# A change to a kernel

A Trainium2 kernel in raw Bass. Each change is traced through the code before it is run; then its result is given, and at the end why.

## The inputs

From the reference program:

~~~python
kernel_name = 'mk_gnn_preln_d4_gnn_r8_a6dd3f'
~~~

The reference program's inputs, by name, type and shape:

~~~text
x: float32 [6250, 64]
src: int32 [200000]
dst: int32 [200000]
edge_attr_16: float32 [200000, 16]
edge_attr_32: float32 [200000, 32]
L0_gnn_W_msg: float32 [2, 144, 128]
L0_gnn_b_msg: float32 [2, 128]
L0_gnn_W_ih: float32 [2, 192, 128]
L0_gnn_W_hh: float32 [2, 192, 64]
L0_gnn_b_ih: float32 [2, 192]
L0_gnn_b_hh: float32 [2, 192]
L1_gnn_W1: float32 [64, 128]
L1_gnn_b1: float32 [128]
L1_gnn_W2: float32 [128, 64]
L1_gnn_b2: float32 [64]
L2_gnn_W_l: float32 [64, 64]
L2_gnn_b_l: float32 [64]
L2_gnn_W_r: float32 [64, 64]
L2_gnn_W_e: float32 [16, 64]
L2_gnn_b_e: float32 [64]
L3_gnn_W1: float32 [64, 160]
L3_gnn_b1: float32 [64]
L3_gnn_W2: float32 [64, 64]
L3_gnn_b2: float32 [64]
L3_gnn_w_ih: float32 [192, 64]
L3_gnn_w_hh: float32 [192, 64]
L3_gnn_b_ih: float32 [192]
L3_gnn_b_hh: float32 [192]
~~~

## The kernel

This version passes the check below. Parts that the changes do not touch are left out, as marked.

~~~python
import concourse.bass as bass
from concourse import mybir
from contextlib import ExitStack
P = 128
N = 6250
E = 200000
H = 64
F16, F32 = 16, 32
NT = -(-N // P)
TB = 4
NB = -(-NT // TB)
NTP = NB * TB
# ... lines 13 to 48 left out
CHB = CH + 5
# ... lines 50 to 55 left out
HX = H + 2 + E16W
# ... lines 57 to 69 left out
def gnn(nc, D, out):
    with ExitStack() as ctx:
# ... lines 72 to 75 left out
        def sem(name):
            return ctx.enter_context(nc.semaphore(name))
# ... lines 78 to 87 left out
        amat = [a.bitcast(f8).rearrange("p (s d) -> p s d", d=P) for a in amat_w]
# ... lines 89 to 134 left out
        W = {k: sb("sb_" + k, list(a.shape)) for k, a in D.items() if k[0] == "w"}
        scr = sb("scr", [P, 3 * CHP])
        hsp = [a.bitcast(bf16).rearrange("p (t f) -> p t f", f=3 * H) for a in (scr[:, 0:NT * 3 * H // 2], hsp_odd)]
# ... lines 138 to 144 left out
        VR = 4
# ... lines 146 to 233 left out
        msg_h = msg_w.bitcast(bf16).rearrange("p (q n k f w) -> p q n k f w", q=DEEP, k=3, f=H, w=2)[:, :, :, :, :, 1]
        net_used = [0]
        def net_part():
            net_used[0] += DEEP * GC * P // 2
            assert net_used[0] <= TC
            return arena[:, net_used[0] - DEEP * GC * P // 2:net_used[0]]
        masks = net_part().bitcast(bf16).rearrange("p (q d j) -> p q d j", q=DEEP, j=GC)
        onehotT = net_part().bitcast(bf16).rearrange("p (q e) -> p q e", q=DEEP)
        dst_rows = net_part().bitcast(bf16).rearrange("p (q e) -> p q e", q=DEEP)
        e32t = net_part()[0:2 * F32, :].rearrange("p (q e) -> p q e", q=DEEP)
        drel = sb("drel", [P, 4, GC], i16)
        gath_w = late_part(GC * 3 * H // 2)
        gath = parts3(gath_w)
        qblk = gath_w[:, 0:TB * H].rearrange("p (n f) -> p n f", f=H)
        qsp = hsp[1]
        hstage = late_part3(TB, HX)
        hT = late_part(TB * P)[0:HX, :]
        uT_odd = aT
        hT_odd = late[0:HX, 0:TB * P]
        rz = late_part3(TB, 2 * H)
        rest0 = late_part3(TB, H)
        rest1 = late_part3(TB, H)
        ps_all = ps("ps_all", [P, 8, 512])
        ps_front = ps_all[:, 0:3, :]
        ps_back = ps_all[:, 3:6, :]
        ps_flat = ps_all[:, :, :].rearrange("p b c -> p (b c)")
        ps_sums = ps_flat[:, 0:NT * SLOT].rearrange("p (t c) -> p t c", c=SLOT)[:, :, 0:3 * E16W]
        ps_zz = ps_front[:, 0:2, :]
        ps_t = ps_front[:, 2, :]
        ps_a = ps_back[:, 0, :]
        ps_m = ps_back[:, 1, :]
        ps_acc = ps_back[:, 2, :]
        ps_z = [ps_zz[:, 0, :], ps_zz[:, 1, :]]
        ps_g_odd = ps_zz[:, :, :].rearrange("p b (c f) -> p (b c) f", f=256)
        ps_g = ps_all[:, 6:8, :].rearrange("p b (c f) -> p (b c) f", f=256)
        ps_d = ps_all[:, 6:8, :]
        ps_pq = ps_acc[:, :].rearrange("p (n f) -> p n f", f=2 * H)
        edge_z = [z[:, :, 0:2 * 3 * H].rearrange("p b (c k f) -> p b c k f", c=2, k=3) for z in (ps_front, ps_back)]
        bank_w = [ps_z[0], ps_z[1], ps_t, ps_a]
        bank_c = [ps_t, ps_a, ps_m]
        FIRST = 4 * 512
        bank_d = [ps_flat[:, FIRST + b * 512:FIRST + b * 512 + 3 * HW] for b in range(2)]
        table = nc.dram_tensor("table", (NT * P, 3 * H), bf16).ap()
        ptable = nc.dram_tensor("ptable", (NT * P, H), f32).ap()
        a_dram = nc.dram_tensor("a_dram", (NT, P, TC // 4), f32).ap()
        low_dram = nc.dram_tensor("low_dram", (CHP * P,), bf16).ap()
        dst_dram = nc.dram_tensor("dst_dram", (P, CHP // 2), f32).ap()
        itiles_dram = nc.dram_tensor("itiles_dram", (P, P * SC // 2), f32).ap()
        vis_dram = nc.dram_tensor("vis_dram", (1, VW * 6 + GL), f32).ap()
        sums_dram = nc.dram_tensor("sums_dram", (P, NT * HW), f32).ap()
        s_x = sem("s_x")
        s_load = sem("s_load")
        s_cst = sem("s_cst")
        s_cum = sem("s_cum")
        s_rel = sem("s_rel")
        s_mask = sem("s_mask")
        s_ones = sem("s_ones")
        s_cumd = sem("s_cumd")
        s_mm = sem("s_mm")
        s_dst = sem("s_dst")
        s_edge = sem("s_edge")
        s_zero = sem("s_zero")
        s_bnd = sem("s_bnd")
        s_bndf = sem("s_bndf")
        s_tab = sem("s_tab")
        s_wsem = sem("s_wsem")
        s_keys = sem("s_keys")
        s_woh = [sem(f"s_woh{i}") for i in range(GS)]
        s_win = sem("s_win")
        s_winf = [sem(f"s_winf{i}") for i in range(GF)]
        s_at = [sem("s_at0"), sem("s_at1")]
        s_ast = [sem("s_ast0"), sem("s_ast1")]
        s_atf = [sem("s_atf0"), sem("s_atf1")]
        s_build = sem("s_build")
        s_al = [sem(f"s_al{j}") for j in range(4)]
        s_alf = [sem(f"s_alf{j}") for j in range(4)]
        s_or = sem("s_or")
        s_d = sem("s_d")
        s_df = sem("s_df")
# ... lines 313 to 318 stand in the diff
        s_pool = sem("s_pool")
        s_sq = sem("s_sq")
        s_sqd = sem("s_sqd")
        s_oh = sem("s_oh")
        s_ohT = sem("s_ohT")
        s_seg = [sem(f"s_seg{b}") for b in range(TH)]
        s_e16 = sem("s_e16")
        s_e3 = sem("s_e3")
        s_e2 = sem("s_e2")
        s_st = sem("s_st")
        s_last = sem("s_last")
        s_lg = sem("s_lg")
        s_lgd = sem("s_lgd")
        s_hrdy = sem("s_hrdy")
        s_tw = sem("s_tw")
        s_twd = sem("s_twd")
        s_idx = sem("s_idx")
        s_g = [sem(f"s_g{j}") for j in range(GC)]
        s_gf = [sem(f"s_gf{b}") for b in range(TH)]
        s_acc = sem("s_acc")
        s_accf = sem("s_accf")
        s_et = [sem(f"s_et{q}") for q in range(DEEP)]
        s_db = [sem(f"s_db{q}") for q in range(DEEP)]
        s_sg = sem("s_sg")
        s_done = sem("s_done")
        s_vt = sem("s_vt")
        s_cols = sem("s_cols")
        s_ge = sem("s_ge")
        s_rows = sem("s_rows")
        s_dl = sem("s_dl")
        s_low = sem("s_low")
        s_lowd = sem("s_lowd")
        s_row = [sem(f"s_row{r}") for r in range(RING)]
        s_land = sem("s_land")
        s_free = sem("s_free")
        s_y = sem("s_y")
        s_z = sem("s_z")
        s_r1 = sem("s_r1")
        s_rl = sem("s_rl")
        s_aux = sem("s_aux")
        s_park = sem("s_park")
        s_side = sem("s_side")
        s_xl = sem("s_xl")
        s_dn = sem("s_dn")
        s_red = sem("s_red")
        s_dfr = sem("s_dfr")
        s_so = sem("s_so")
        s_sof = sem("s_sof")
        s_sl = sem("s_sl")
        s_wc = sem("s_wc")
        s_wcd = sem("s_wcd")
        s_stg = sem("s_stg")
        s_tp = sem("s_tp")
        s_stgf = sem("s_stgf")
        s_uT = sem("s_uT")
        s_hT = sem("s_hT")
        s_a = sem("s_a")
        s_aT = sem("s_aT")
        s_gt = sem("s_gt")
        s_gtf = sem("s_gtf")
        s_rz = sem("s_rz")
        s_rzf = sem("s_rzf")
        s_cd = sem("s_cd")
        s_cdd = sem("s_cdd")
        s_th = sem("s_th")
        s_hb = sem("s_hb")
        s_qf = sem("s_qf")
        s_hst = sem("s_hst")
        s_pq = sem("s_pq")
        s_pt = sem("s_pt")
        s_out = sem("s_out")
        def upper(a):
            return a.bitcast(bf16).rearrange("p n (f w) -> p n f w", w=2)[:, :, :, 1]
        def bc(ap2, n):
            return ap2.unsqueeze(2).broadcast_to([ap2.shape[0], ap2.shape[1], n])
        def first_chunk(eng, lo, g, size=GC, last=CH + GC - 1):
            return nc.s_assert_within(eng.snap(lo + g * size), 0, last, skip_runtime_bounds_check_because=
                                      "the last group starts at or below this chunk")
        def visits(eng, block, first, last):
            lim = [(0, PAD_C), (0, PAD_C), (0, NT - 1), (0, NT - 1), (1, NG), (0, PAD_C)]
            _, vals = nc.values_load_multi_w_load_instructions(
                visit_tab[0:1, ds(block, 1), first:last, :].rearrange("o b a w -> o (b a w)"), engines=[eng.engine],
# ... lines 401 to 411 left out
        def all_visits(eng, first, last, visit):
            for n, regs in enumerate(visits(eng, 0, first, last)):
                visit(n, n, *regs)
            with eng.Fori(1, NV // 4 - 1) as i:
                for m, regs in enumerate(visits(eng, i, first, last)):
                    visit(None, m, *regs)
            for n0 in (NV // 4 * 4 - 4, NV // 4 * 4):
                for m, regs in enumerate(visits(eng, n0 // 4, first, last)):
# ... lines 420 to 446 left out
        def _(sp):
# ... lines 448 to 491 left out
            with sp.Fori(1, NT // 2) as i:
# ... lines 493 to 503 left out
            def dense():
                with sp.Fori(0, NT // 4) as i:
# ... lines 506 to 515 left out
            def write_table(k):
                sp.dma_start(table.rearrange("(t p) f -> p t f", p=P), hsp[k % 2][:, :, :]).then_inc(s_tw, 16)
# ... lines 518 to 559 left out
            with sp.Fori(1, NG // RING) as i:
# ... lines 561 to 570 left out
        def _(pool):
            pool.memset(vcol_h[:, 0:1], 1.0)
            pool.iota(pcol_i[:, :], [[0, 1]], base=0, channel_multiplier=1)
            pool.iota(cidx_i, [[1, CHP]], base=1, channel_multiplier=0).then_inc(s_cst, 1)
            for s in (s_gtf, s_rzf, s_accf, s_df, s_dfr, s_sof, *s_gf, *s_seg, *s_woh, *s_winf, *s_atf, *s_alf, s_qf):
                pool.sem_inc(s, 1)
            for s in (s_df, s_dfr, s_sof):
                pool.sem_inc(s, 1)
            pool.memset(ident[:, :], 0.0).then_inc(s_pool, 1)
            pool.wait_ge(s_pool, 1)
            pool.sem_inc(s_pool, -1)
            pool.affine_select(out=ident[:, :], in_=ident[:, :], compare_op=ALU.not_equal, fill=1.0,
                               base=0, pattern=[[-1, P]], channel_multiplier=1)
            pool.memset(ident_h[:, :], 0.0).then_inc(s_pool, 1)
            pool.wait_ge(s_pool, 1)
            pool.sem_inc(s_pool, -1)
            pool.affine_select(out=ident_h[:, :], in_=ident_h[:, :], compare_op=ALU.not_equal, fill=1.0,
                               base=0, pattern=[[-1, P]], channel_multiplier=1)
            pool.memset(later[:, :], 0.0).then_inc(s_pool, 1)
            pool.wait_ge(s_pool, 1)
            pool.sem_inc(s_pool, -1)
            pool.affine_select(out=later[:, :], in_=later[:, :], compare_op=ALU.is_ge, fill=-1.0,
                               base=0, pattern=[[1, P]], channel_multiplier=-1)
            pool.memset(ones_sq[:, :], 1.0)
            pool.memset(zeros[:, :], 0.0)
            pool.memset(zrow_h[:, :], 0.0)
            pool.memset(ones_c[:, :], 1.0).then_inc(s_ones, 1)
            pool.memset(flag[:, :], 0)
            pool.memset(deg[:, :], 0.0).then_inc(s_zero, 1)
            pool.wait_ge(s_tab, 1)
            pool.sem_inc(s_tab, -1)
            pool.wait_ge(s_e16, 16)
            for n in range(NV):
                pool.wait_ge(s_e2, n + 1)
                pool.tensor_tensor(eparts[:, n % VR, 2, :, :], eparts[:, n % VR, 1, :, :], eparts_h[:, n % VR, 1, :, :],
                                   ALU.subtract).then_inc(s_e3, 1)
            pool.wait_ge(s_last, 1)
            pool.sem_inc(s_last, -1)
            for t in range(NT):
                pool.indirect_dma_start(last_rows[:, t, :], None, D["e16"],
                                        bass.IndirectOffsetOnAxis(ap=last_i[:, t:t + 1], axis=0)).then_inc(s_lg, 16)
            pool.wait_ge(s_lg, 16 * NT)
            pool.sem_inc(s_lgd, 1)
            def spread():
                pool.wait_ge(s_twd, 1)
                pool.sem_inc(s_twd, -1)
                with pool.Fori(0, NT) as t:
                    lo, ng = load_range(pool, t)
                    with pool.Fori(0, ng) as g:
                        c = first_chunk(pool, lo, g)
                        for b in range(TH):
                            pool.wait_ge(s_gf[b], 1)
                            pool.sem_inc(s_gf[b], -1)
                            pool.tensor_copy(idx_st[:, 2 * b:2 * b + 2], src_i[:, ds(c + 2 * b, 2)]).then_inc(s_idx, 1)
                            pool.wait_ge(s_idx, 1)
                            pool.sem_inc(s_idx, -1)
                            for j in (2 * b, 2 * b + 1):
                                pool.indirect_dma_start(
                                    gath[:, j, :], None, table,
                                    bass.IndirectOffsetOnAxis(ap=idx_st[:, j:j + 1], axis=0)).then_inc(s_g[j], 16)
            pool.wait_ge(s_flag, 1)
            pool.sem_inc(s_flag, -1)
            big = pool.value_load(flag[0:1, 0:1], min_val=0, max_val=1)
            def after(ins):
                ins.then_inc(s_pool, 1)
                pool.wait_ge(s_pool, 1)
                pool.sem_inc(s_pool, -1)
            def split_block(parts, n):
                pool.wait_ge(s_hb, 1)
                pool.sem_inc(s_hb, -1)
                r0, r1 = rest0[:, 0:n, :], rest1[:, 0:n, :]
                after(pool.tensor_copy(r0, qblk[:, 0:n, :]))
                pool.sem_inc(s_qf, 1)
                after(pool.tensor_copy(parts[:, :, 0:H], r0))
                after(pool.tensor_tensor(r1, r0, parts[:, :, 0:H], ALU.subtract))
                after(pool.tensor_copy(parts[:, :, H:2 * H], r1))
                after(pool.tensor_tensor(r0, r1, parts[:, :, H:2 * H], ALU.subtract))
                after(pool.tensor_copy(parts[:, :, 2 * H:3 * H], r0))
            def split_blocks(k):
# ... lines 650 to 655 stand in the diff
                if k < 4:
                    pool.sem_inc(s_hrdy, 1)
            pool.wait_ge(s_side, 80)
            for k in range(5):
                with pool.If(big):
                    spread()
                split_blocks(k)
            pool.wait_ge(s_twd, 1)
            pool.sem_inc(s_twd, -1)
            pool.sem_inc(s_free, RING)
            for g in range(NG):
                pool.wait_ge(s_free, 1)
                pool.sem_inc(s_free, -1)
                for j in range(GC):
                    pool.indirect_dma_start(
                        grow[:, g % RING, j, :], None, ptable,
                        bass.IndirectOffsetOnAxis(ap=src_i[:, g * GC + j:g * GC + j + 1], axis=0)).then_inc(s_row[g % RING], 16)
        @block.scalar
        def _(act):
            def norm():
                act.wait_ge(s_sq, 1)
                act.sem_inc(s_sq, -1)
                act.activation(norm_sq, norm_c, ACT.Square).then_inc(s_sqd, 1)
                act.wait_ge(s_sq, 1)
                act.sem_inc(s_sq, -1)
                act.activation(rstd[:, :], rstd[:, :], ACT.Sqrt).then_inc(s_sqd, 1)
            def copy_uT(to=uT):
                act.wait_ge(s_tp, 1)
                act.sem_inc(s_tp, -1)
                act.sem_inc(s_stgf, 1)
                act.copy(to[:, :], ps_t[:, :]).then_inc(s_uT, 1)
            def copy_hT(to=hT):
                act.copy(to[:, :], ps_m[0:HX, :]).then_inc(s_hT, 1)
            def sigmoid(g):
                act.wait_ge(s_gt, 1)
                act.sem_inc(s_gt, -1)
                act.wait_ge(s_rzf, 1)
                act.sem_inc(s_rzf, -1)
                act.activation(rz[:, :, :], g[:, :, H:3 * H], ACT.Sigmoid).then_inc(s_rz, 1)
            def gates(g):
                sigmoid(g)
                tanh()
            def tanh():
                act.wait_ge(s_cd, 1)
                act.sem_inc(s_cd, -1)
                act.activation(cand[:, :, :], cand[:, :, :], ACT.Tanh).then_inc(s_th, 1)
            def gru():
                act.preload_act_table(ACT.Sigmoid)
                def turned(b):
                    copy_uT((uT, uT_odd)[b % 2])
                    copy_hT((hT, hT_odd)[b % 2])
                turned(0)
                turned(1)
                for b in range(NB):
                    sigmoid((ps_g, ps_g_odd)[b % 2])
                    if b + 2 < NB:
                        turned(b + 2)
                    tanh()
            def split(parts, rows, rest, scale=1.0):
                for i in range(len(SPLIT)):
                    t0, t1 = SPLIT[i]
                    if i == 0:
                        act.wait_ge(s_sp1, 1)
                        act.sem_inc(s_sp1, -1)
                    act.activation(parts[:, t0:t1, 0:H], rows[:, t0:t1, :], ACT.Copy, scale=scale).then_inc(s_sp2, 1)
                for p in (1, 2):
                    for t0, t1 in SPLIT:
                        act.wait_ge(s_sp1, 1)
                        act.sem_inc(s_sp1, -1)
                        act.activation(parts[:, t0:t1, p * HW:p * HW + H], rest[:, t0:t1, :],
                                       ACT.Copy).then_inc(s_sp2, 1)
            act.preload_act_table(ACT.Copy)
            act.wait_ge(s_tab, 1)
            act.sem_inc(s_tab, -1)
            act.wait_ge(s_e16, 16)
            def features(n, c, t):
                if n >= VR:
                    act.wait_ge(s_st, n - VR + 1)
# ... lines 734 to 754 left out
            def tile_keys(before, b):
                lo, n = load_range(act, before, (6, 7))
                with act.Fori(0, n) as g:
# ... lines 758 to 761 left out
            def build_tile(b):
# ... lines 763 to 766 left out
                for w in range(WT):
# ... lines 768 to 770 left out
                    act.activation(amat[b][:, :, w * DW:(w + 1) * DW],
# ... lines 772 to 779 left out
            with act.Fori(0, NT // 2) as i:
# ... lines 781 to 790 left out
            for b in range(NB):
# ... lines 792 to 808 left out
            with act.Fori(1, NB):
# ... lines 810 to 816 left out
            with act.Fori(0, NB):
# ... lines 818 to 820 left out
            with act.Fori(0, NB):
# ... lines 822 to 832 left out
            with act.Fori(1, NB):
# ... lines 834 to 851 left out
        def _(pe):
            def zero_acc(stop):
                return pe.matmul(ps_acc[:, 0:3 * H], zrow_h[0:1, 0:P], zrow_h[0:1, 0:3 * H], start=not stop, stop=stop)
            def spread(k):
                total = pe.value_load(tile_tab[0:1, NT:NT + 1, 2], min_val=0, max_val=NT * GMAX)
                first = pe.snap(total * k * big)
                with pe.Fori(0, NT) as t:
                    (ng,) = load_range(pe, t, (1,))
                    before = pe.value_load(tile_tab[0:1, ds(t, 1), 2:3].rearrange("o w a -> o (w a)"), min_val=0, max_val=NT * GMAX)
                    pe.wait_ge(s_accf, 1)
                    pe.sem_inc(s_accf, -1)
                    zero_acc(False)
                    def add(g):
                        landed = pe.snap((first + before + g + 1) * 16)
                        for b in range(TH):
                            pe.wait_ge(s_oh, 1)
                            pe.sem_inc(s_oh, -1)
                            for j in (2 * b, 2 * b + 1):
                                pe.wait_ge(s_g[j], landed)
                                m = pe.matmul(ps_acc[:, 0:3 * H], onehot[:, j, :], gath[:, j, :], start=False, stop=False)
                            m.then_inc(s_seg[b], 1)
                            pe.drain().then_inc(s_gf[b], 1)
                    with pe.Fori(0, ng) as g:
                        add(g)
                    zero_acc(True).then_inc(s_acc, 1)
            def edge_net():
                def new(t, m):
                    z = (ps_front, ps_back)[m % 2]
                    pe.wait_ge(s_ohT, 1)
                    pe.sem_inc(s_ohT, -1)
                    for j in range(GC):
                        pe.matmul(z[:, j // 2, j % 2 * 3 * H:(j % 2 + 1) * 3 * H], onehotT[:, m, j * P:(j + 1) * P],
                                  qsp[:, ds(t, 1), :], start=j % 2 == 0, stop=False)
                    for b in range(TH):
                        last = pe.matmul(edge_z[m % 2][:, b, :, 0, :], e32t[:, m, b * P:(b + 1) * P],
                                         W["w_e3"][:, :].rearrange("p (c f) -> p c f", f=H), start=False, stop=True)
                    last.then_inc(s_z, 1)
                def seg(m):
                    pe.wait_ge(s_rl, 1)
                    pe.sem_inc(s_rl, -1)
                    for j in range(GC):
                        last = pe.matmul(ps_d[:, m % 2, 0:3 * H], masks[:, m, :, j], msg_h[:, m, j, :, :],
                                         start=j == 0, stop=j == GC - 1)
                    last.then_inc(s_sg, 1)
                def visit(n, m, t):
                    if n is None or n + 2 < NV:
                        new(t, (m + 2) % DEEP)
                    seg(m)
                new(0, 0)
                pe.wait_ge(s_side, 80)
                t1 = pe.value_load(visit_tab[0:1, 0:1, 2, 3:4].rearrange("o b w -> o (b w)"), min_val=0, max_val=NT - 1)
                new(t1, 1)
                all_visits(pe, 3, 4, visit)
            def front(u, hh):
                pe.wait_ge(s_stg, 1)
                pe.sem_inc(s_stg, -1)
                if u:
                    for j in range(TB):
                        last = pe.transpose(ps_t[:, j * P:(j + 1) * P], stage[:, j, :], ident[:, :])
                if hh:
                    for j in range(TB):
                        last = pe.transpose(ps_m[0:HX, j * P:(j + 1) * P], hstage[:, j, :], ident[:, :])
                last.then_inc(s_tp, 1)
            def turned():
                pe.wait_ge(s_uT, 1)
                pe.sem_inc(s_uT, -1)
                pe.wait_ge(s_hT, 1)
                pe.sem_inc(s_hT, -1)
            def gate_products(k, odd=False):
                g, u, hh = (ps_g_odd, uT_odd, hT_odd) if odd else (ps_g, uT, hT)
                for j in range(TB):
                    col = slice(j * P, (j + 1) * P)
                    pe.matmul(g[:, j, :], hh[:, col], W[f"w_h{k}"][:, :], start=True, stop=False)
                    last = pe.matmul(g[:, j, 0:3 * H], u[:, col], W[f"w_i{k}"][:, :], start=False, stop=True)
                last.then_inc(s_gt, 1)
            def gru(k):
                front(True, True)
                turned()
                front(True, True)
                for b in range(NB):
                    if b == NB - 1:
                        pe.wait_ge(s_cdd, 1)
                        pe.sem_inc(s_cdd, -1)
                    gate_products(k, b % 2 == 1)
                    if b + 1 < NB:
# ... lines 937 to 956 stand in the diff
                for j in range(TB):
                    last = pe.transpose(ps_m[0:HX, j * P:(j + 1) * P], hstage[:, j, :], ident[:, :])
                last.then_inc(s_tp, 1)
            def late_products():
                pe.wait_ge(s_hT, 1)
                pe.sem_inc(s_hT, -1)
                pe.wait_ge(s_accf, 1)
                pe.sem_inc(s_accf, -1)
                for j in range(TB):
                    last = pe.matmul(ps_pq[:, j, :], hT[0:H + 2, j * P:(j + 1) * P], W["w_pq"][:, :], start=True, stop=True)
                last.then_inc(s_pq, 1)
            def layer(k, first=None, second=None, hh=None, pq=False):
                def turn():
                    front(True, hh is not None)
                def product(b):
                    pe.wait_ge(s_uT, 1)
                    pe.sem_inc(s_uT, -1)
                    first(b).then_inc(s_a, 1)
                def gates():
                    if hh is None:
                        pe.wait_ge(s_aT, 1)
                        pe.sem_inc(s_aT, -1)
                    else:
                        turned()
                    pe.wait_ge(s_gtf, 1)
                    pe.sem_inc(s_gtf, -1)
                    if hh is None:
                        for j in range(TB):
                            last = second(j, slice(j * P, (j + 1) * P))
                        last.then_inc(s_gt, 1)
                    else:
                        gate_products(hh)
                def block(b, late, tiles=(None, None, None)):
                    if tiles[0] is not None:
                        tile(k, tiles[0])
                    turn()
                    if tiles[1] is not None:
                        tile(k, tiles[1])
                    if hh is not None:
                        gates()
                    else:
                        product(b)
                    if late:
                        late_rows()
                    if tiles[2] is not None:
                        tile(k, tiles[2])
                    if late:
# ... lines 1004 to 1019 stand in the diff
                    with pe.Fori(2 if pq else 1, NB - 1) as b:
                        block(b - 1, pq, (0, 1, 2))
                        tile(k, 3)
                    tile(k, 0)
                    block(NB - 2, pq)
                    block(NB - 1, pq)
                if pq:
                    late_rows()
                    late_products()
            def first_dense(b):
                pe.wait_ge(s_dn, 1)
                pe.sem_inc(s_dn, -1)
                pe.wait_ge(s_df, 1)
                pe.sem_inc(s_df, -1)
                for i in range(NT):
                    last = pe.matmul(bank_d[b], amat[b][:, i, :], hsp_first[:, i, :], start=i == 0, stop=i == NT - 1)
                last.then_inc(s_d, 1)
            def build_tile(t, before, dense=False):
                if True:
                    for k in range(WT):
                        if k == 1 and before is not None:
                            first_dense(before)
                        if k == 0:
                            mores = load_runs(pe, more_tab[0:1, ds(t, 1), 0, :].rearrange("o t w -> o (t w)"),
                                              (GWMAX - 1,))
                        i, rest, more = k % GF, GF + k % 2, mores[k]
                        pe.wait_ge(s_winf[i], 1)
                        pe.sem_inc(s_winf[i], -1)
                        def product(u, j, **flags):
                            return pe.matmul(bank_w[i][:, 0:WC], oh_lo[u][:, j, :], oh_hi[u][:, j, :],
                                             **{"start": False, "stop": False, **flags})
                        pe.wait_ge(s_wsem, 1)
                        pe.sem_inc(s_wsem, -1)
                        product(i, 0, start=True)
                        for j in range(1, GW - 1):
                            product(i, j)
                        with pe.If(more):
                            with pe.Fori(0, more):
                                for u in (GF, GF + 1) if dense else (rest,):
                                    pe.wait_ge(s_wsem, 1)
                                    pe.sem_inc(s_wsem, -1)
                                    for j in range(GW):
                                        m = product(u, j)
                                    m.then_inc(s_woh[u], 1)
                        product(i, GW - 1, stop=True).then_inc(s_win, 1)
            pe.wait_ge(s_cst, 1)
            for k in range(13):
                pe.wait_ge(s_bnd, k + 1)
                for a in range(2):
                    for half in range(2):
                        m = pe.matmul(bank_w[2 * a + half][0:1, 0:NW // 2], vcol_h[:, 0:1],
                                      bounds[k % 8 * 2 + a][:, half * (NW // 2):(half + 1) * (NW // 2)],
                                      start=k == 0, stop=k == 12)
                m.then_inc(s_bndf, 1)
            pe.wait_ge(s_ones, 1)
            pe.sem_inc(s_ones, -1)
            pe.wait_ge(s_vt, 1)
            pe.sem_inc(s_vt, -1)
            for k in range(3):
                m = pe.matmul(ps_acc[:, k:k + 1], rowg[:, k, 0:P].rearrange("o p -> o p"), ones_c[0:1, 0:1], start=True, stop=True)
            m.then_inc(s_cols, 1)
            pe.wait_ge(s_ge, 1)
            pe.sem_inc(s_ge, -1)
            pe.matmul(ps_d[0:1, 0, 0:VW], vcol_h[:, 0:1], ge_visit, start=True, stop=True)
            pe.matmul(ps_d[0:1, 1, 0:VW], vcol_h[:, 1:2], ge_visit, start=True, stop=True)
            pe.matmul(ps_m[0:1, 0:GL], vcol_h[:, 1:2], ge_here[:, 0:GL], start=True, stop=True).then_inc(s_rows, 1)
            pe.wait_ge(s_tab, 1)
            pe.sem_inc(s_tab, -1)
            pe.wait_ge(s_e16, 16)
            def zero_sums(stop):
                for b in range(-(-NT * SLOT // 512)):
                    last = pe.matmul(ps_all[:, b, :], zrow_h[0:1, 0:P],
                                     zrow_h[0:1, 0:SLOT].unsqueeze(1).broadcast_to([1, 512 // SLOT, SLOT]),
                                     start=not stop, stop=stop)
                return last
            zero_sums(False)
            def feature_sums(n, t):
                to = ps_flat[:, ds(t * SLOT, 3 * E16W)].rearrange("p (k f) -> p k f", k=3)
                pe.wait_ge(s_mask, n + 1)
                pe.wait_ge(s_e3, n + 1)
                for j in range(SC):
                    last = pe.matmul(to, otile[:, n % VR, :, j], eparts_h[:, n % VR, :, j, :],
                                     start=False, stop=False)
                last.then_inc(s_st, 1)
            for n in range(NV):
                if n % 4 == 0:
                    tiles = visit_tiles(pe, n // 4)
                feature_sums(n, tiles[n % 4])
            zero_sums(True).then_inc(s_st, 1)
            pe.wait_ge(s_cum, 1)
            pe.sem_inc(s_cum, -1)
            pe.matmul(ps_acc[:, 0:NTP], later[:, :], deg[:, :], start=True, stop=False)
            pe.matmul(ps_acc[:, 0:NTP], ones_sq[:, :], rstd[:, :], start=False, stop=True).then_inc(s_cumd, 1)
            pe.wait_ge(s_load, 16 * n_load)
            for k in range(3):
                pe.matmul(bank_c[k][0:HX, 0:256], ident[0:HX, 0:HX], W[f"w_h{k}"][:, :], start=True, stop=False)
                pe.matmul(bank_c[k][0:HX, 0:3 * H], W[f"w_x{k}"][:, :], W[f"w_i{k}"][:, :], start=False, stop=True)
                pe.matmul(bank_c[k][:, 256:256 + 3 * H], W[f"w_a{k}"][:, :], W[f"w_i{k}"][:, :], start=True,
                          stop=True).then_inc(s_wc, 1)
            pe.wait_ge(s_wcd, 3)
            pe.sem_inc(s_wcd, -3)
            pe.wait_ge(s_build, 1)
            pe.sem_inc(s_build, -1)
            build_tile(0, None, True)
            build_tile(1, 0, True)
            with pe.Fori(1, DENSE // 2) as i:
                build_tile(i * 2, 1, True)
                build_tile(i * 2 + 1, 0, True)
            with pe.Fori(DENSE // 2, NT // 2) as i:
                build_tile(i * 2, 1)
                build_tile(i * 2 + 1, 0)
            build_tile(NT - 1, 1)
            first_dense(0)
            pe.wait_ge(s_or, 1)
            pe.sem_inc(s_or, -1)
            pe.matmul(ps_m[0:1, 0:1], ones_c[:, :], lohi[:, 7:8], start=True, stop=True).then_inc(s_flag1, 1)
            pe.wait_ge(s_flag, 1)
            pe.sem_inc(s_flag, -1)
            big = pe.value_load(flag[0:1, 0:1], min_val=0, max_val=1)
            with pe.If(big):
                spread(0)
            gru(0)
            pe.wait_ge(s_aux, 1)
            pe.sem_inc(s_aux, -1)
            for b in range(NB):
                if b >= 2:
                    pe.wait_ge(s_hT, 1)
                    pe.sem_inc(s_hT, -1)
                for j in range(TB):
                    last = pe.transpose((ps_m, ps_acc)[b % 2][0:H, j * P:(j + 1) * P], aux[:, b * TB + j, :], ident[:, :])
                last.then_inc(s_tp, 1)
            pe.wait_ge(s_hT, 2)
            pe.sem_inc(s_hT, -2)
# ... lines 1153 to 1161 stand in the diff
            def mean(b):
# ... lines 1163 to 1170 stand in the diff
        def _(v):
            def link(ins):
                ins.then_inc(s_v, 1)
                v.wait_ge(s_v, 1)
                v.sem_inc(s_v, -1)
            def block_of(buf, b):
                return buf[:, ds(b * TB, TB), :]
            def norm():
                link(v.reduce_sum(mu[:, :], norm_x, AX))
                link(v.tensor_scalar(mu[:, :], mu[:, :], 1.0 / H, None, ALU.mult))
                v.tensor_tensor(norm_c, norm_x, bc(mu[:, :], H), ALU.subtract).then_inc(s_sq, 1)
                v.wait_ge(s_sqd, 1)
                v.sem_inc(s_sqd, -1)
                link(v.reduce_sum(rstd[:, :], norm_sq, AX))
                link(v.tensor_scalar(rstd[:, :], rstd[:, :], 1.0 / H, EPS, ALU.mult, ALU.add))
                v.reciprocal(rstd[:, :], rstd[:, :]).then_inc(s_sq, 1)
                v.wait_ge(s_sqd, 1)
                v.sem_inc(s_sqd, -1)
                link(v.scalar_tensor_tensor(out=h[:, :, :], in0=norm_c, scalar=0.0,
                                            in1=bc(rstd[:, :], H), op0=ALU.max, op1=ALU.mult))
            def norm_block(b):
                xb = block_of(x, b)
                link(v.reduce_sum(mu4[:, :], xb, AX))
                link(v.tensor_scalar(mu4[:, :], mu4[:, :], 1.0 / H, None, ALU.mult))
                link(v.tensor_tensor(cand[:, :, :], xb, bc(mu4[:, :], H), ALU.subtract))
                link(v.tensor_tensor(dif[:, :, :], cand[:, :, :], cand[:, :, :], ALU.mult))
                link(v.reduce_sum(rstd4[:, :], dif[:, :, :], AX))
                link(v.tensor_scalar(rstd4[:, :], rstd4[:, :], 1.0 / H, EPS, ALU.mult, ALU.add))
                v.reciprocal(rstd4[:, :], rstd4[:, :]).then_inc(s_sq, 1)
                v.wait_ge(s_sqd, 1)
                v.sem_inc(s_sqd, -1)
                link(v.scalar_tensor_tensor(out=block_of(h, b), in0=cand[:, :, :], scalar=0.0,
                                            in1=bc(rstd4[:, :], H), op0=ALU.max, op1=ALU.mult))
            def make_onehots(c, b):
                v.wait_ge(s_seg[b], 1)
                v.sem_inc(s_seg[b], -1)
                v.tensor_tensor(onehot[:, 2 * b:2 * b + 2, :], bc(dst_s[:, ds(c + 2 * b, 2)], P),
                                itile[:, :].unsqueeze(1).broadcast_to([P, 2, P]), ALU.is_equal).then_inc(s_oh, 1)
            def tile_sum(t):
                v.wait_ge(s_acc, 1)
                v.sem_inc(s_acc, -1)
                link(v.tensor_reduce(pair[:, ds(t, 1), 0:H],
                                     ps_acc[:, 0:3 * H].rearrange("p (k f) -> p f k", k=3), AX, ALU.add))
                v.sem_inc(s_accf, 1)
            def spread():
                with v.Fori(0, NT) as t:
                    lo, ng = load_range(v, t)
                    link(v.tensor_scalar(itile[:, :], iota_h[:, 0:P], tbase[:, ds(t, 1)], None, ALU.subtract))
                    with v.Fori(0, ng) as g:
                        c = first_chunk(v, lo, g)
                        for b in range(TH):
                            make_onehots(c, b)
                    tile_sum(t)
                link(v.tensor_scalar(pair[:, 0:NT, 0:H], pair[:, 0:NT, 0:H], 1.0 / SCALE, None, ALU.mult))
            def edge_net():
                def mask(m, n2):
                    return v.tensor_tensor(masks[:, m, :, :], drel[:, n2, :].unsqueeze(1).broadcast_to([P, P, GC]),
                                           itiles[:, :, :], ALU.is_equal)
                def relative(c, t, n2):
                    return v.tensor_scalar(drel[:, n2, :], dst_s[:, ds(c, GC)], tbase[:, ds(t, 1)], None, ALU.add)
                def turned(m):
                    v.wait_ge(s_db[m], 16)
                    v.sem_inc(s_db[m], -16)
                    v.wait_ge(s_et[m], 16)
                    v.sem_inc(s_et[m], -16)
                    v.tensor_scalar(onehotT[:, m, :], dst_rows[:, m, :], pcol[:, 0:1], None, ALU.is_equal).then_inc(s_ohT, 1)
                def summed(m):
                    v.wait_ge(s_sg, 1)
                    v.sem_inc(s_sg, -1)
                    return v.tensor_reduce(red[:, m % 2, :], ps_d[:, m % 2, 0:3 * H].rearrange("p (k f) -> p f k", k=3),
                                           AX, ALU.add)
                def total(t, m):
                    sums = pair[:, ds(t, 1), 0:H].rearrange("p t f -> p (t f)")
                    return v.tensor_tensor(sums, sums, red[:, m % 2, :], ALU.add)
                def visit(n, m, c2, before, t2, g1):
                    def has(k):
                        return n is None or 0 <= n + k < NV
                    q = nc.s_assert_within(v.snap((g1 + (RING - 1)) % RING), 0, RING - 1,
# ... lines 1249 to 1322 left out
            def gru(k):
# ... lines 1324 to 1341 left out
                def block(b):
# ... lines 1343 to 1347 left out
                    if b + 3 < NB:
# ... lines 1349 to 1352 left out
                    if b == NB - 3:
# ... lines 1354 to 1369 left out
                for b in range(NB):
# ... lines 1371 to 1373 left out
            def layer(staged, update, early=None, phases=True, pq=None):
# ... lines 1375 to 1378 left out
                def red(j):
                    v.wait_ge(s_d, 1)
                    v.sem_inc(s_d, -1)
                    v.sem_inc(s_alf[j], 1)
                    link(v.tensor_reduce(stage[:, j, 0:H], ps_z[j % 2][:, 0:3 * H].rearrange("p (k f) -> p f k", k=3),
# ... lines 1384 to 1398 left out
                with v.If(big):
# ... lines 1400 to 1402 left out
                    with v.Fori(1, NB) as b:
# ... lines 1404 to 1413 left out
                    update(NB - 1)
                    if pq:
                        v.sem_inc(s_pt, 1)
                with v.Else():
# ... lines 1418 to 1420 left out
                    if pq:
                        step(1, False)
                        with v.Fori(2, PT_B + 2) as b:
                            step(b, True)
                        v.sem_inc(s_pt, 1)
                        with v.Fori(PT_B + 2, NB - 1) as b:
                            step(b, True)
                    else:
                        with v.Fori(1, NB - 1) as b:
# ... lines 1430 to 1433 left out
                    if pq:
                        pq(NB - 3)
                    if early:
                        early()
                    staged(NB - 1)
                    update(NB - 2)
                    if pq:
                        pq(NB - 2)
                    if early:
                        early()
                    update(NB - 1)
                stage_free()
                if pq:
                    pq(NB - 1)
# ... lines 1448 to 1490 left out
            def last_sums(t):
                v.wait_ge(s_d, 1)
                v.sem_inc(s_d, -1)
                link(sums_of(first_sums[:, t, :], bank_d[t % 2]))
                v.sem_inc(s_df, 1)
            def build_tile(t, sums, dense=False):
                if sums:
# ... lines 1498 to 1500 left out
                    v.wait_ge(s_d, 1)
                    v.sem_inc(s_d, -1)
# ... lines 1503 to 1509 left out
                for k in range(WT):
# ... lines 1511 to 1526 left out
                    with v.If(more):
                        with v.Fori(0, more) as g:
# ... lines 1529 to 1594 left out
            here, last, ahead = rowg[:, 1, 0:P], rowg[:, 3, 1:], rowg[:, 3, 0:P]
# ... lines 1596 to 1599 left out
            sixths(last, rowf[:, 3, :])
            link(v.tensor_tensor(last, last, here, ALU.max))
            v.tensor_tensor(rowg[:, 2, 0:P], ahead, here, ALU.subtract)
            link(v.tensor_tensor(rowf[:, 2, :], last, here, ALU.subtract))
# ... lines 1604 to 1677 left out
            for k in range(NTQ):
                last = v.scalar_tensor_tensor(out=src_words[:, :, k], in0=srch[:, 0:CHB], scalar=float(k), in1=src_byte,
                                              op0=ALU.is_equal, op1=ALU.mult)
            link(last)
# ... lines 1682 to 1686 left out
            with v.Fori(0, 2) as t:
                build_tile(t, False, True)
            with v.Fori(2, DENSE) as t:
                build_tile(t, True, True)
            with v.Fori(DENSE, NT) as t:
# ... lines 1692 to 1782 left out
    I = {k: np.asarray(a) for k, a in inputs.items()}
# ... lines 1784 to 1836 left out
~~~

## The check

Each version is built for the chip and then run in the instruction-level simulator with its race detector on. The run must end, and the outputs must be finite and agree with the reference within bounds. A version can fail by a data race, a semaphore race, a deadlock, NaN or inf, wrong values, a read of memory that it has not written, or a refusal by the build. The simulator fills memory that was never written with NaN and refuses most reads of bytes that still belong to an earlier tile.

## Change 1, to the kernel above

~~~diff
--- before.py
+++ after.py
@@ -313,6 +313,7 @@
         s_sp1 = sem("s_sp1")
         s_sp2 = sem("s_sp2")
         s_hsp = sem("s_hsp")
+        s_most = sem("s_most")
         s_flag1 = sem("s_flag1")
         s_flag = sem("s_flag")
         s_v = sem("s_v")
@@ -650,6 +651,7 @@
                 to = hsp[(k + 1) % 2]
                 with pool.Fori(0, NB - 1) as b:
                     split_block(to[:, ds(b * TB, TB), :], TB)
+                pool.sem_inc(s_most, 1)
                 t = (NB - 1) * TB
                 split_block(to[:, t:NT, :], NT - t)
                 pool.sem_inc(s_hsp, 1)
@@ -937,20 +939,41 @@
                         turned()
                     if b + 2 < NB:
                         front(True, True)
-            def tile(k, b):
+            MOST = (NB - 1) * TB
+            def products(k, b, i0, i1):
+                for i in range(i0, i1):
+                    last = pe.matmul(ps_z[b % 2][:, 0:3 * H], amat[b][:, i, :], hsp[k % 2][:, i, :],
+                                     start=(i == 0), stop=(i == NT - 1))
+                return last
+            def tile_ready(b):
                 pe.wait_ge(s_al[b], 16)
                 pe.sem_inc(s_al[b], -16)
                 pe.wait_ge(s_df, 1)
                 pe.sem_inc(s_df, -1)
-                for i in range(NT):
-                    last = pe.matmul(ps_z[b % 2][:, 0:3 * H], amat[b][:, i, :], hsp[k % 2][:, i, :],
-                                     start=(i == 0), stop=(i == NT - 1))
-                last.then_inc(s_d, 1)
+            def tile(k, b):
+                tile_ready(b)
+                products(k, b, 0, NT).then_inc(s_d, 1)
+            def all_rows():
+                pe.wait_ge(s_hsp, 1)
+                pe.sem_inc(s_hsp, -1)
+            def first_tiles(k):
+                for b in (1, 0):
+                    tile_ready(b)
+                    products(k, b, 0, MOST)
+                all_rows()
+                for b in range(2):
+                    products(k, b, MOST, NT).then_inc(s_d, 1)
+                for b in range(2, TB):
+                    tile(k, b)
             def dense(k):
-                with pe.Fori(0, NT // 4):
+                first_tiles(k)
+                with pe.Fori(1, NT // 4):
                     for b in range(4):
                         tile(k, b)
                 tile(k, 0)
+            def most_rows():
+                pe.wait_ge(s_most, 1)
+                pe.sem_inc(s_most, -1)
             def late_rows():
                 pe.wait_ge(s_hst, 1)
                 pe.sem_inc(s_hst, -1)
@@ -1004,16 +1027,15 @@
                         late_products()
                     if hh is None:
                         gates()
-                pe.wait_ge(s_hsp, 1)
-                pe.sem_inc(s_hsp, -1)
+                most_rows()
                 with pe.If(big):
+                    all_rows()
                     spread(k)
                     block(0, False)
                     with pe.Fori(1, NB) as b:
                         block(b, pq)
                 with pe.Else():
-                    for j in range(TB):
-                        tile(k, j)
+                    first_tiles(k)
                     if pq:
                         block(0, False, (0, 1, 2))
                         tile(k, 3)
@@ -1153,9 +1175,9 @@
             layer(1, hh=1)
             layer(2, lambda b: pe.matmul(ps_a[:, :], W["w_c1"][:, :], uT[:, :], start=True, stop=True),
                   lambda j, col: pe.matmul(ps_g[:, j, 0:H], aT[:, col], W["w_c2"][:, :], start=True, stop=True))
-            pe.wait_ge(s_hsp, 1)
-            pe.sem_inc(s_hsp, -1)
+            most_rows()
             with pe.If(big):
+                all_rows()
                 spread(3)
             with pe.Else():
                 dense(3)
@@ -1163,8 +1185,8 @@
                 pe.matmul(ps_a[:, :], W["w_l"][:, :], uT[:, :], start=True, stop=False)
                 return pe.matmul(ps_a[:, :], W["w_le"][:, :], auxT[:, ds(b * (TB * P), TB * P)], start=False, stop=True)
             layer(4, mean, lambda j, col: pe.transpose(ps_g[:, j, 0:H], aT[0:H, col], ident[0:H, 0:H]), pq=True)
-            pe.wait_ge(s_hsp, 1)
-            pe.sem_inc(s_hsp, -1)
+            most_rows()
+            all_rows()
             edge_net()
             gru(2)
         @block.vector
~~~

### Trace

1. The diff, hunk by hunk.
   - A new semaphore `s_most`.
   - Pool `split_blocks`: `pool.sem_inc(s_most, 1)` after the loop over blocks 0..NB-2, before the last block and `s_hsp`.
   - PE: `tile` is split into `tile_ready` (`s_al[b]`, `s_df`) and `products` (`ps_z[b % 2]`, `amat[b]`, `hsp[k % 2]`). New `all_rows`, `first_tiles` and `most_rows`. `dense` starts with `first_tiles` and loops from 1.
   - `layer`: `s_hsp` wait becomes `most_rows`, `all_rows` moves into `If(big)`, and the four first tiles become `first_tiles(k)`.
   - Before `dense(3)`: the same replacement.
   - Before `edge_net()`: `most_rows()` then `all_rows()`.

2. Sizes. N = 6250 gives NT = 49, NB = 13, MOST = 48. The pool loop `Fori(0, NB - 1)` runs b = 0..11 and writes rows 0..47. The last block writes `to[:, 48:49, :]`. PE's early `products(k, b, 0, MOST)` reads i = 0..47, and the later call reads i = 48 only. The ranges match and neither is empty, so `last` is always bound.

3. Does `s_most` rise before row 47 has landed? The last write in `split_block` is `after(pool.tensor_copy(parts[:, :, 2 * H:3 * H], r0))`. `after` attaches the increment to the copy and waits for it. The three part writes all go through `after`, so the following `sem_inc`, a sequencer operation, comes after their completion. The pool's write of row 48 can overlap PE's reads of rows 0..47, but the bytes are disjoint. Closed.

4. Semaphore balance. Pool gives five `s_most` and five `s_hsp`, for k = 0..4. PE takes `s_most` in layers 1, 2, before dense 3, in layer 4 and before `edge_net`: five. In each of the first four, exactly one branch calls `all_rows`: directly under `If(big)`, or inside `first_tiles`. The last takes it outright. That is five `s_hsp`. A second `s_most` needs blocks of the next layer, which need PE's tiles after it has consumed the first. No surplus token builds up.

5. Bank tokens. `s_df` is raised once in the first pool list and once in the second, so it starts at 2. `first_tiles` takes two tokens before it produces any `s_d`. Can that hang? All 49 tiles of the preceding layer have already been issued with their `s_d` increments, so Vector can return both tokens without PE. PE's last block of the previous layer, including its gates, is also issued earlier in PE program order. The lines of `red` that return `s_df` are left out, but the passing code needs one return per tile.

6. Is the bank free when the early matmuls start? The last tile of a layer is number 48, with b = 0, in `ps_z[0]`; number 47 has b = 3, in `ps_z[1]`. Formerly `s_hsp` implied that the last block was finished. Now only block 11 is implied. The loop is `for b in (1, 0)`. The first token proves at least that tile 47 is reduced, which frees bank 1. The second token leaves none outstanding, so tile 48 is reduced and bank 0 is free. The reversed order matches the token order. In the printed Vector branch, `staged(NB - 1)` also precedes `update(NB - 2)`. The question closes.

7. Do other users of banks 0 and 1 remain? `ps_g_odd` covers `ps_zz`, which is banks 0 and 1, and is used by `gru(0)` for odd b. The last odd block is 11; block 12 uses `ps_g` in banks 6 and 7. The updated rows of block 11 depend on its gate reads, and `s_most` needs block 11 split. The Vector lines raising `s_hb` are left out; that data dependence is what is visible. The aux transposes use `ps_m` and `ps_acc`, banks 4 and 5. In layers, gates go to `ps_g`, products to `ps_a` and `ps_pq`, transposes to `ps_t`, `ps_m` and, in layer 4, `ps_g`. None is bank 0 or 1. `bank_d` starts at column 2048, banks 4 and 5.

8. Accumulation. Tile 1 opens bank 1 with `start` at i = 0 and stays open while tile 0 opens bank 0. The Trainium skill's PSUM page says that a first matmul clears the bits of only its own 2 KiB bank in the written quadrants. Two open groups in different banks therefore do not disturb each other. At i = 48, `start` is False and `stop` True, so each adds to its own sum. `ps_z[b][:, 0:3 * H]` is 192 columns, inside one bank.

9. Completion order towards Vector. The second loop is `range(2)`: tile 0 finishes and raises `s_d`, then tile 1. Vector's `red(j)` takes j = 0 from `ps_z[0]` first, so the order still agrees. The skill's TensorE page states that matmuls complete in program order, so tile 0's increment covers all 49 of its products. `s_alf[0]` is raised after that `s_d`, so a reload of `amat[0]` cannot overtake the reads.

10. Loading. PE waits `s_al[1]` then `s_al[0]` before `all_rows`. The buffers' previous users are tiles 45 and 48, whose reductions release them without any new PE work. The SP order of loads and `write_table` is partly left out; even if a load followed a table write waiting on `s_hrdy`, the pool reaches `s_hrdy` with no help from PE at this point. No cycle forms.

11. Tile counts. `dense`: 4 + 11·4 + 1 = 49, and b = 0 for the last. Middle trip 6 handles tiles 24..27. `layer`: 4 tiles at the start as before, the rest unchanged. Under `big`, `all_rows` precedes `spread(k)`, restoring the old order.

12. Old contents of `hsp`. Pool's row 48 in split k overwrites the buffer last read by PE in layer k - 1. Those matmuls precede layer k's `s_d` increments, on which every block of split k depends. This chain survives, since the first `s_d` of layer k still comes after all matmuls of layer k - 1. `edge_net` reads `qsp[:, ds(t, 1), :]` only after `all_rows`.

13. Weighing. One more semaphore is small against the 256 on the core, of which some are reserved, though the total cannot be formed exactly. The riskiest new access is the early `start` matmul into `ps_z[0]` while the previous layer's last block is unfinished; the second `s_df` wait under `for b in (1, 0)` closes it. No printed line leads to a failure, so a pass is forecast.

Verdict before the run: it passes the check (chance of passing: 88 in 100).

### Result

The version passed the check.

## Why change 1 passed

A near version failed with a data race:

~~~text
PsumBankConflict: PSUM bank conflict (core 0): PE WRITE(ps_all) and the earlier DVE READ(ps_all) both use PSUM bank 0, partitions 0-31, and nothing orders them: the earlier instruction is DVE instruction #3652 and engine PE is only synchronized with DVE instructions through #3651.
Prior Instruction I-41019 : DVE TensorReduce out=[dt.float32@arena_set+25312:[[26775, 128], [1, 64]]] in=[dt.float32@ps_all_set:[[4096, 128], [1, 64], [64, 3]]] op=AluOpType.add axis=AxisListType.X  update:S[s_v]++1
[cut]
~~~

From that version to this one:

~~~diff
--- before.py
+++ after.py
@@ -958,5 +958,5 @@
                 pe.sem_inc(s_hsp, -1)
             def first_tiles(k):
-                for b in range(2):
+                for b in (1, 0):
                     tile_ready(b)
                     products(k, b, 0, MOST)
~~~

The delicate place is `first_tiles`. NT = 49 leaves tile 48 as a layer's last, in `ps_z[0]`, bank 0, and tile 47 in `ps_z[1]`, bank 1. `s_df` starts at 2, so the first wait of the next pass proves only that tile 47 has been reduced; the second proves tile 48. `for b in (1, 0):` spends the first token on bank 1 and the second on bank 0, so each `start` matmul follows the last read of its bank.

The near version had `for b in range(2):`. It wrote bank 0 after the first token. Its message names a PE write against a DVE `TensorReduce` that reads `ps_all` from offset 0 as `[1, 64], [64, 3]`, with PE synchronized only through #3651 while the read is #3652. These numbers count DVE instructions, not reductions: PE is synchronized only up to just before this read. The read has the shape of `ps_z[0]` in `red`, and is likely tile 48's sum; the message does not say which layer.

Before the change, `s_hsp` followed the last block as well, whose update depends on tile 48's sum, so ascending order was covered. Where block 11 is split before tile 48 is reduced, `s_most` drops that cover and leaves `s_df` to order the bank. The deciding count comes from the code; the message confirms the bank and the missing order.

On a chip. No chip run of this version is shown, and a pass in the simulator leaves that open.

The trace in hindsight. The forecast was right. Step 6 decided it: the token order against banks 1 and 0, which is exactly what the near version lacked. Step 10 is too general: "The buffers' previous users are tiles 45 and 48" fails for layer 1. There `build_tile(NT - 1, 1)` runs `first_dense(1)` for tile 47 on `amat[1]`, and `first_dense(0)` takes tile 48 on `amat[0]`; the verdict is unaffected. Steps 5, 7 and 10 rest partly on left-out Vector and SP lines: the `s_df` returns, the raising of `s_hb`, and the order of loads against table writes. The pass settles these doubts for the simulated run only; the `big` branch is not shown to have been taken.

To carry over. When a wait on the whole previous result is relaxed to most of it, recount what each remaining free-bank token proves. With an odd tile count over two PSUM banks, check that the banks are taken in the order in which the tokens release them.
